# A change to a kernel

A Trainium2 kernel in Tile for eight cores. Each change is traced through the code before it is run; then its result is given, and at the end why.

## The inputs

From the reference program:

~~~python
kernel_name = 'mk_conv_preact_d2_conv_nhwc16_8150a6'
_drawn_inputs = setup_float32
def setup_float32(seed: int = 0):
    np.random.seed(seed)
    _w = jnp.asarray
    def _rec_inputs():
        import jax
        import jax.numpy as jnp
        _gk = jax.random.key(0)
        x = -7.109e-05 + 0.9999 * jax.random.normal(jax.random.fold_in(_gk, 1), (64, 256, 256, 16), jnp.float32)
        return x
    x = _rec_inputs()
    def _L0_conv_setup():
        import jax, jax.numpy as jnp
        import numpy as np
        from jax import lax
        N, H, W, C = (64, 256, 256, 16)
        O, K = (16, 3)
        key = jax.random.key(0)
        k_in, k_u, k_v, k_w = jax.random.split(key, 4)
        u = jax.random.normal(k_u, (O, K), dtype=jnp.float32) * np.sqrt(2.0 / (O + K)).astype(np.float32)
        v = jax.random.normal(k_v, (O, K), dtype=jnp.float32) * np.sqrt(2.0 / (O + K)).astype(np.float32)
        w = jax.random.normal(k_w, (O, C), dtype=jnp.float32) * np.sqrt(2.0 / (O + C)).astype(np.float32)
        b = jnp.zeros((O,), dtype=jnp.float32)
        inputs = jax.random.normal(k_in, (N, H, W, C), dtype=jnp.float32)
        return {'inputs': inputs, 'u': u, 'v': v, 'w': w, 'b': b}
    _L0_conv_all = _L0_conv_setup()
    _L0_conv_in = {k: v for k, v in _L0_conv_all.items() if k in ('u', 'v', 'w', 'b', )}
    del _L0_conv_all
    def _L1_conv_setup():
        import jax, jax.numpy as jnp
        import numpy as np
        from jax import lax
        N, H, W, C = (64, 256, 256, 16)
        O, K = (16, 3)
        key = jax.random.key(0)
        k_in, k_u, k_v, k_w = jax.random.split(key, 4)
        u = jax.random.normal(k_u, (O, K), dtype=jnp.float32) * np.sqrt(2.0 / (O + K)).astype(np.float32)
        v = jax.random.normal(k_v, (O, K), dtype=jnp.float32) * np.sqrt(2.0 / (O + K)).astype(np.float32)
        w = jax.random.normal(k_w, (O, C), dtype=jnp.float32) * np.sqrt(2.0 / (O + C)).astype(np.float32)
        b = jnp.zeros((O,), dtype=jnp.float32)
        inputs = jax.random.normal(k_in, (N, H, W, C), dtype=jnp.float32)
        return {'inputs': inputs, 'u': u, 'v': v, 'w': w, 'b': b}
    _L1_conv_all = _L1_conv_setup()
    _L1_conv_in = {k: v for k, v in _L1_conv_all.items() if k in ('u', 'v', 'w', 'b', )}
    del _L1_conv_all
    return {
        "x": x,
        "L0_conv_u": _L0_conv_in["u"],
        "L0_conv_v": _L0_conv_in["v"],
        "L0_conv_w": _L0_conv_in["w"],
        "L0_conv_b": _L0_conv_in["b"],
        "L1_conv_u": _L1_conv_in["u"],
        "L1_conv_v": _L1_conv_in["v"],
        "L1_conv_w": _L1_conv_in["w"],
        "L1_conv_b": _L1_conv_in["b"],
    }
def setup_float32(seed=0):
    import zlib
    import numpy as np
    out = dict(_drawn_inputs(seed))
    spreads = {'L0_conv_b': (0.0, 0.1), 'L1_conv_b': (0.0, 0.1)}
    factors = {}
    for name, (base, spread) in spreads.items():
        noise = np.random.default_rng([zlib.crc32(name.encode()), seed]).standard_normal(out[name].shape)
        drawn = base * np.exp(spread * noise) if base else spread * noise
        out[name] = jnp.asarray(drawn.astype(out[name].dtype))
    for name, factor in factors.items():
        out[name] = (out[name] * factor).astype(out[name].dtype)
    return out
def setup_inputs():
    return {k: jnp.asarray(v).astype(jnp.bfloat16) for k, v in setup_float32(0).items()}
~~~

## The kernel

This version passes the check below.

~~~python
from contextlib import ExitStack
import numpy as np
from concourse import mybir, bass
from concourse.libnrt import PhysicalAddress, get_dma_mask_from_physical, logical_to_physical_core_id
F32 = mybir.dt.float32
BF = mybir.dt.bfloat16
ALU = mybir.AluOpType
ACTF = mybir.ActivationFunctionType
POOL = mybir.EngineType.Pool
PERIODS = 9
def input_shard_spec():
    return {}
def _tables():
    p = np.arange(128)
    r, wi, c = p // 64, (p // 16) % 4, p % 16
    mc = (c[:, None] == np.arange(16)[None]).astype(np.float32)
    wo = np.arange(6) - 1
    mu = np.zeros((128, 3, 6), np.float32)
    for j in range(3):
        mu[:, j, :] = (wi[:, None] - wo[None] + 1) == j
    mv = np.zeros((128, 3, 3), np.float32)
    for i in range(3):
        for ro in range(2):
            mv[:, i, ro] = (r - ro + 1) == i
        mv[:, i, 2] = np.where(r == 0, i == 2, i == 0)
    mg = np.zeros((128, 2, 32), np.float32)
    for g in range(8):
        mg[:, :, g * 4 : g * 4 + 4] = ((c // 2) == g)[:, None, None]
    ident = np.eye(128, dtype=np.float32)
    return np.concatenate([a.reshape(128, -1) for a in (mc, mu, mv, mg, ident)], axis=1)
def kernel(tc, ins, outs):
    nc = tc.nc
    x, out = ins["x"], outs[0]
    ov = out[:].rearrange("n (p r) w c -> n p r (w c)", r=2)
    pid = nc.sync.partition_id()
    tab = _tables()
    tabd = nc.inline_tensor(tab, name="tables")
    groups = [list(range(8))]
    def image(k, r):
        if k < 4:
            return 8 * k + r
        if k < 8:
            return 31 + 7 * (k - 4) + r if r else None
        return {1: 61, 2: 62, 3: 63, 4: 60}.get(r)
    def image_index(k):
        if k < 4:
            return pid + 8 * k
        if k < 8:
            return pid + (31 + 7 * (k - 4))
        return (pid & 3) + 60
    with (
        tc.sbuf_pool(name="const", bufs=1) as const,
        tc.sbuf_pool(name="xp", bufs=1) as xp,
        tc.sbuf_pool(name="op", bufs=4) as op,
        tc.sbuf_pool(name="sm", bufs=2) as sm,
        tc.psum_pool(name="ptp", bufs=2) as ptp,
        tc.psum_pool(name="pcv", bufs=3) as pcv,
        ExitStack() as late,
    ):
        setup_pool = tc.sbuf_pool(name="setup", bufs=1)
        su = setup_pool.__enter__()
        nc.scalar.preload_act_table(ACTF.Sqrt)
        X = {}
        XB = [xp.tile([128, 2, 4096], BF, name=f"x{i}") for i in range(4)]
        def load(k, parts):
            X[k] = XB[k % 4]
            src = x[bass.ds(image_index(k), 1)].rearrange("n (p r) w c -> (n p) r (w c)", r=2)
            def go():
                n = 4096 // parts
                for h in range(parts):
                    nc.sync.dma_start(out=X[k][:, :, h * n : (h + 1) * n], in_=src[:, :, h * n : (h + 1) * n])
            if k < 4:
                go()
            else:
                with tc.If(pid > 0):
                    go()
        load(0, 4)
        T = su.tile([128, tab.shape[1]], F32, name="T")
        nc.scalar.dma_start(out=T[:], in_=tabd[:])
        us = su.tile([128, 2, 16, 3], BF, name="us")
        vs = su.tile([128, 2, 16, 3], BF, name="vs")
        ws = su.tile([128, 2, 16, 16], BF, name="ws")
        bs = su.tile([128, 2, 16], BF, name="bs")
        for L in range(2):
            for t, nm in ((us, "u"), (vs, "v"), (ws, "w")):
                src = ins[f"L{L}_conv_{nm}"][:, :].flatten().rearrange("(o f) -> o f", o=1)
                nc.scalar.dma_start(out=t[:, L].rearrange("p a b -> p (a b)"), in_=src.broadcast_to([128, src.shape[1]]))
            src = ins[f"L{L}_conv_b"][:].rearrange("(o f) -> o f", o=1)
            nc.scalar.dma_start(out=bs[:, L], in_=src.broadcast_to([128, 16]))
        for k in range(1, 4):
            load(k, 2)
        o = 0
        mc = T[:, o : o + 16]
        o += 16
        mu = T[:, o : o + 18].rearrange("p (j w) -> p j w", j=3)
        o += 18
        mv = T[:, o : o + 9].rearrange("p (i r) -> p i r", i=3)
        o += 9
        mgt = const.tile([128, 2, 32], F32, name="mgt")
        mg = mgt[:]
        nc.gpsimd.tensor_copy(out=mg, in_=T[:, o : o + 64].rearrange("p (s g) -> p s g", s=2))
        o += 64
        ident = const.tile([128, 128], BF, name="ident")
        nc.gpsimd.tensor_copy(out=ident[:], in_=T[:, o : o + 128])
        ones = const.tile([128, 128], BF, name="ones")
        nc.gpsimd.memset(ones[:], 1.0 / 128)
        onesf = const.tile([128, 128], F32, name="onesf")
        nc.gpsimd.memset(onesf[:], 1.0 / 512)
        epst = const.tile([128, 1], F32, name="epst")
        nc.gpsimd.memset(epst[:], 1e-5)
        sts = [const.tile([128, 2, 8, 4], F32, name=f"st{i}") for i in range(2)]
        for t in sts:
            nc.gpsimd.memset(t[:], 0.0)
        junk = const.tile([128, 2, 128, 2], BF, name="junk")
        XTs = [const.tile([128, 64, 132], BF, name=f"xt{i}") for i in range(2)]
        for xt in XTs:
            nc.gpsimd.memset(xt[:, :, 1:2], 0.0)
            nc.gpsimd.memset(xt[:, :, 130:131], 0.0)
        Ws, brow = [], []
        for L in range(2):
            wm = su.tile([128, 16, 16], F32, name="wm")
            nc.gpsimd.tensor_tensor(out=wm[:], in0=ws[:, L], in1=mc.unsqueeze(1).broadcast_to([128, 16, 16]), op=ALU.mult)
            A = su.tile([128, 16], F32, name="A")
            nc.vector.tensor_reduce(out=A[:], in_=wm[:], op=ALU.add, axis=mybir.AxisListType.X)
            U = su.tile([128, 6, 16], F32, name="U")
            V = su.tile([128, 3, 16], F32, name="V")
            for dst, m, src, n in ((U, mu, us, 6), (V, mv, vs, 3)):
                for j in range(3):
                    a = m[:, j, :].unsqueeze(2).broadcast_to([128, n, 16])
                    b = src[:, L, :, j].unsqueeze(1).broadcast_to([128, n, 16])
                    if j == 0:
                        nc.gpsimd.tensor_tensor(out=dst[:], in0=a, in1=b, op=ALU.mult)
                    else:
                        t = su.tile([128, 6, 16], F32, name="tmpw")
                        nc.gpsimd.tensor_tensor(out=t[:, :n], in0=a, in1=b, op=ALU.mult)
                        nc.gpsimd.tensor_tensor(out=dst[:], in0=dst[:], in1=t[:, :n], op=ALU.add)
            nc.gpsimd.tensor_tensor(out=V[:], in0=V[:], in1=A[:].unsqueeze(1).broadcast_to([128, 3, 16]), op=ALU.mult)
            W = const.tile([128, 3, 6, 16], BF, name=f"W{L}")
            for rr in range(3):
                nc.gpsimd.tensor_tensor(out=W[:, rr], in0=U[:], in1=V[:, rr].unsqueeze(1).broadcast_to([128, 6, 16]), op=ALU.mult)
            br = const.tile([128, 32, 16], BF, name=f"br{L}")
            nc.gpsimd.tensor_copy(out=br[:], in_=bs[:, L].unsqueeze(1).broadcast_to([128, 32, 16]))
            Ws.append(W)
            brow.append(br)
        setup_pool.__exit__(None, None, None)
        slp = late.enter_context(tc.sbuf_pool(name="sl", bufs=3, reuse_waits="tile"))
        NACT = 4
        def stat_ops(bn, st, xt, half, nact):
            v = xt[:].rearrange("p r (w c) -> p r w c", c=16)
            def one(g):
                src = v[:, :, half * 128 : (half + 1) * 128, 2 * g : 2 * g + 2]
                if g < 8 - nact:
                    nc.vector.bn_stats(out=bn[:, g, half, :], in_=src)
                else:
                    nc.scalar.activation(out=junk[:], in_=src, func=ACTF.Identity, scale=1.0 / 256, accum_out=st[:, 0, g, half : half + 1])
                    nc.scalar.activation(out=junk[:], in_=src, func=ACTF.Square, scale=1.0 / 16, accum_out=st[:, 1, g, half : half + 1])
            order = [g for p in zip(range(8 - nact), range(8 - nact, 8)) for g in p] if nact == 4 else list(range(8))
            return [lambda g=g: one(g) for g in order]
        def finish_stats(bn, st, nact):
            n = 8 - nact
            t = bn[:, :n].rearrange("p g h (e s) -> p (g h e) s", s=3)
            s0 = st[:, 0, :n].rearrange("p g k -> p (g k)")
            s1 = st[:, 1, :n].rearrange("p g k -> p (g k)")
            nc.vector.tensor_copy(out=s0, in_=t[:, :, 1])
            sq = sm.tile([128, 32], F32, name="sq")
            nc.vector.tensor_tensor(out=sq[:, : 4 * n], in0=t[:, :, 1], in1=t[:, :, 1], op=ALU.mult)
            nc.vector.scalar_tensor_tensor(out=s1, in0=t[:, :, 2], scalar=1.0 / 256, in1=sq[:, : 4 * n], op0=ALU.mult, op1=ALU.add)
            ps = ptp.tile([128, 2, 32], F32, name="pstat", tag="tp")
            nc.tensor.matmul(ps[:].rearrange("p a b -> p (a b)"), lhsT=onesf[:], rhs=st[:].rearrange("p a g b -> p (a g b)"), start=True, stop=True)
            pr = sm.tile([128, 2, 32], F32, name="pr")
            nc.vector.tensor_tensor(out=pr[:], in0=ps[:], in1=mg, op=ALU.mult)
            me = sm.tile([128, 2], F32, name="me")
            nc.vector.tensor_reduce(out=me[:], in_=pr[:], op=ALU.add, axis=mybir.AxisListType.X)
            var = sm.tile([128, 1], F32, name="var")
            nc.vector.scalar_tensor_tensor(out=var[:], in0=me[:, 0:1], scalar=me[:, 0:1], in1=me[:, 1:2], op0=ALU.mult, op1=ALU.subtract)
            nc.vector.tensor_scalar(out=var[:], in0=var[:], scalar1=-1.0, scalar2=0.0, op0=ALU.mult, op1=ALU.max)
            sd = sm.tile([128, 1], F32, name="sd")
            nc.scalar.activation(out=sd[:], in_=var[:], func=ACTF.Sqrt, bias=epst[:])
            rs = sm.tile([128, 1], F32, name="rs")
            nc.vector.reciprocal(out=rs[:], in_=sd[:])
            nb = sm.tile([128, 1], F32, name="nb")
            nc.vector.scalar_tensor_tensor(out=nb[:], in0=me[:, 0:1], scalar=-1.0, in1=rs[:], op0=ALU.mult, op1=ALU.mult)
            return rs, nb
        def transposes(i, xt, XT, rs, nb):
            tp = ptp.tile([128, 8, 128], BF, name="tp")
            for b in range(8):
                for r in range(2):
                    nc.tensor.transpose(out=tp[64 * r : 64 * r + 64, b], in_=xt[:, r, (8 * i + b) * 64 : (8 * i + b + 1) * 64], identity=ident[:])
            nc.scalar.activation(out=XT[:, 8 * i : 8 * i + 8, 2:130], in_=tp[:], func=ACTF.Identity, scale=rs[:], bias=nb[:])
        def conv(L, g, XT):
            ps = pcv.tile([128, 2, 512], F32, name="cps")
            W = Ws[L]
            for ro in range(2):
                nc.tensor.matmul(ps[:, ro], lhsT=ones[:], rhs=brow[L][:].rearrange("p a b -> p (a b)"), start=True, stop=False, skip_group_check=True)
            jobs = []
            for bi in range(-1, 9):
                b = 8 * g + bi
                if not 0 <= b < 64:
                    continue
                a, z = max(-1, -4 * bi), min(4, 31 - 4 * bi)
                jobs.append((b, (4 * bi + a) * 16, (4 * bi + z + 1) * 16, a + 1, z + 2))
            for b, c0, c1, a, z in jobs:
                for ro in range(2):
                    nc.tensor.matmul(ps[:, ro, c0:c1], lhsT=XT[:, b, 2:130], rhs=W[:, ro, a:z].rearrange("p a b -> p (a b)"), start=False, stop=False, skip_group_check=True)
            for n, (b, c0, c1, a, z) in enumerate(jobs):
                last = n == len(jobs) - 1
                nc.tensor.matmul(ps[:, 0, c0:c1], lhsT=XT[64:128, b, 1:129], rhs=W[64:128, 2, a:z].rearrange("p a b -> p (a b)"), start=False, stop=last, skip_group_check=True)
                nc.tensor.matmul(ps[:, 1, c0:c1], lhsT=XT[0:64, b, 3:131], rhs=W[0:64, 2, a:z].rearrange("p a b -> p (a b)"), start=False, stop=last, skip_group_check=True)
            return ps
        def gather(k, q, oc):
            senders = [r for r in range(1, 8) if image(k, r) is not None]
            slot = slp.tile([128, 7, 2, 1024], BF, name="slot")
            with tc.collective(replica_groups=groups, sems=1, shared_outs=[slot[:]], alternate_barrier_sems=True) as cc:
                for arm in tc.SwitchCoreId([POOL]):
                    rank = arm.logical % 8
                    base = arm.logical - rank
                    phys = [logical_to_physical_core_id(base + r, arm.node_id_4, trn_type="TRN2") for r in range(8)]
                    me = arm.pa.phys
                    if rank in senders:
                        pa = PhysicalAddress.from_phys(phys[0], node_id=arm.node_id_4)
                        cc.remote_dma(
                            slot[:, rank - 1],
                            oc[:],
                            remote_sem=cc.sems[0],
                            pid=pa.pnc,
                            routing_id=pa.rid,
                            dma_engine_mask=get_dma_mask_from_physical(me, phys[0]),
                        )
                    else:
                        cc.wait_entry_barrier(synchronizes=[slot[:]])
                        if rank == 0:
                            tot = sum(bin(get_dma_mask_from_physical(phys[r], me)).count("1") for r in senders)
                            cc.wait_inc(cc.sems[0], tot, acquire=[slot[:]])
            with tc.If(pid == 0):
                if image(k, 0) is not None:
                    nc.sync.dma_start(out=ov[image(k, 0), :, :, q * 1024 : (q + 1) * 1024], in_=oc[:])
                for r in senders:
                    nc.sync.dma_start(out=ov[image(k, r), :, :, q * 1024 : (q + 1) * 1024], in_=slot[:, r - 1])
        BN = {}
        def bnt(key):
            BN[key] = sm.tile([128, 8, 2, 6], F32, name=f"bn{key[1]}")
            return BN[key]
        def layer(L, k):
            XT = XTs[L]
            nact = NACT if L == 0 else 0
            norm = {}
            oc = {}
            def first():
                norm["s"] = finish_stats(BN.pop((k, L)), sts[L], nact)
                if L == 0:
                    bnt((k, 1))
                transposes(0, X[k], XT, *norm["s"])
            def step(g):
                if g < 7:
                    transposes(g + 1, X[k], XT, *norm["s"])
                ps = conv(L, g, XT)
                sl = slice(g * 512, (g + 1) * 512)
                if L == 0:
                    nc.vector.scalar_tensor_tensor(out=X[k][:, :, sl], in0=ps[:], scalar=0.0, in1=X[k][:, :, sl], op0=ALU.max, op1=ALU.add)
                    if g in (3, 7):
                        for f in stat_ops(BN[k, 1], sts[1], X[k], g // 4, 0):
                            f()
                else:
                    if g % 2 == 0:
                        oc["t"] = op.tile([128, 2, 1024], BF, name="oc")
                    o = oc["t"]
                    nc.vector.scalar_tensor_tensor(out=o[:, :, (g % 2) * 512 : (g % 2 + 1) * 512], in0=ps[:], scalar=0.0, in1=X[k][:, :, sl], op0=ALU.max, op1=ALU.add)
                    if g % 2 == 1:
                        gather(k, g // 2, o)
            return [first] + [lambda g=g: step(g) for g in range(8)]
        def stats0(k):
            bnt((k, 0))
            return stat_ops(BN[k, 0], sts[0], X[k], 0, NACT) + stat_ops(BN[k, 0], sts[0], X[k], 1, NACT)
        for f in stats0(0):
            f()
        for f in layer(0, 0):
            f()
        for f in stats0(1):
            f()
        for k in range(PERIODS):
            if 1 <= k and k + 3 < PERIODS:
                load(k + 3, 2)
            b = layer(1, k)
            a = layer(0, k + 1) if k + 1 < PERIODS else []
            s0 = stats0(k + 2) if k + 2 < PERIODS else []
            for i in range(max(len(a), len(b) + 1)):
                if i < len(a):
                    a[i]()
                if 1 <= i <= len(b):
                    b[i - 1]()
                for f in s0[2 * i : 2 * i + 2]:
                    f()
~~~

## The check

Each version is built for the chip and then run in the instruction-level simulator with its race detector on. The run must end, and the outputs must be finite and agree with the reference within bounds. A version can fail by a data race, a semaphore race, a deadlock, NaN or inf, wrong values, a read of memory that it has not written, or a refusal by the build. The simulator fills memory that was never written with NaN and refuses most reads of bytes that still belong to an earlier tile. Tile gives a tile its slot at its first write; tiles of one tag take their slots in the order in which the code first writes them, while other ready work may be reordered; a deadlock over slots is found when the kernel is built.

## Change 1, to the kernel above

~~~diff
--- before.py
+++ after.py
@@ -23,9 +23,9 @@
         for ro in range(2):
             mv[:, i, ro] = (r - ro + 1) == i
         mv[:, i, 2] = np.where(r == 0, i == 2, i == 0)
-    mg = np.zeros((128, 2, 32), np.float32)
+    mg = np.zeros((128, 2, 64), np.float32)
     for g in range(8):
-        mg[:, :, g * 4 : g * 4 + 4] = ((c // 2) == g)[:, None, None]
+        mg[:, :, g * 8 : g * 8 + 8] = ((c // 2) == g)[:, None, None]
     ident = np.eye(128, dtype=np.float32)
     return np.concatenate([a.reshape(128, -1) for a in (mc, mu, mv, mg, ident)], axis=1)
 def kernel(tc, ins, outs):
@@ -96,21 +96,18 @@
         o += 18
         mv = T[:, o : o + 9].rearrange("p (i r) -> p i r", i=3)
         o += 9
-        mgt = const.tile([128, 2, 32], F32, name="mgt")
+        mgt = const.tile([128, 2, 64], F32, name="mgt")
         mg = mgt[:]
-        nc.gpsimd.tensor_copy(out=mg, in_=T[:, o : o + 64].rearrange("p (s g) -> p s g", s=2))
-        o += 64
+        nc.gpsimd.tensor_copy(out=mg, in_=T[:, o : o + 128].rearrange("p (s g) -> p s g", s=2))
+        o += 128
         ident = const.tile([128, 128], BF, name="ident")
         nc.gpsimd.tensor_copy(out=ident[:], in_=T[:, o : o + 128])
         ones = const.tile([128, 128], BF, name="ones")
-        nc.gpsimd.memset(ones[:], 1.0 / 128)
+        nc.gpsimd.memset(ones[:], 1.0 / 64)
         onesf = const.tile([128, 128], F32, name="onesf")
         nc.gpsimd.memset(onesf[:], 1.0 / 512)
         epst = const.tile([128, 1], F32, name="epst")
         nc.gpsimd.memset(epst[:], 1e-5)
-        sts = [const.tile([128, 2, 8, 4], F32, name=f"st{i}") for i in range(2)]
-        for t in sts:
-            nc.gpsimd.memset(t[:], 0.0)
         junk = const.tile([128, 2, 128, 2], BF, name="junk")
         XTs = [const.tile([128, 64, 132], BF, name=f"xt{i}") for i in range(2)]
         for xt in XTs:
@@ -138,79 +135,110 @@
             W = const.tile([128, 3, 6, 16], BF, name=f"W{L}")
             for rr in range(3):
                 nc.gpsimd.tensor_tensor(out=W[:, rr], in0=U[:], in1=V[:, rr].unsqueeze(1).broadcast_to([128, 6, 16]), op=ALU.mult)
-            br = const.tile([128, 32, 16], BF, name=f"br{L}")
-            nc.gpsimd.tensor_copy(out=br[:], in_=bs[:, L].unsqueeze(1).broadcast_to([128, 32, 16]))
+            br = const.tile([128, 16], BF, name=f"br{L}")
+            nc.gpsimd.tensor_copy(out=br[:], in_=bs[:, L])
             Ws.append(W)
             brow.append(br)
         setup_pool.__exit__(None, None, None)
-        slp = late.enter_context(tc.sbuf_pool(name="sl", bufs=3, reuse_waits="tile"))
-        NACT = 4
-        def stat_ops(bn, st, xt, half, nact):
-            v = xt[:].rearrange("p r (w c) -> p r w c", c=16)
-            def one(g):
-                src = v[:, :, half * 128 : (half + 1) * 128, 2 * g : 2 * g + 2]
-                if g < 8 - nact:
-                    nc.vector.bn_stats(out=bn[:, g, half, :], in_=src)
-                else:
-                    nc.scalar.activation(out=junk[:], in_=src, func=ACTF.Identity, scale=1.0 / 256, accum_out=st[:, 0, g, half : half + 1])
-                    nc.scalar.activation(out=junk[:], in_=src, func=ACTF.Square, scale=1.0 / 16, accum_out=st[:, 1, g, half : half + 1])
-            order = [g for p in zip(range(8 - nact), range(8 - nact, 8)) for g in p] if nact == 4 else list(range(8))
-            return [lambda g=g: one(g) for g in order]
-        def finish_stats(bn, st, nact):
-            n = 8 - nact
-            t = bn[:, :n].rearrange("p g h (e s) -> p (g h e) s", s=3)
-            s0 = st[:, 0, :n].rearrange("p g k -> p (g k)")
-            s1 = st[:, 1, :n].rearrange("p g k -> p (g k)")
-            nc.vector.tensor_copy(out=s0, in_=t[:, :, 1])
-            sq = sm.tile([128, 32], F32, name="sq")
-            nc.vector.tensor_tensor(out=sq[:, : 4 * n], in0=t[:, :, 1], in1=t[:, :, 1], op=ALU.mult)
-            nc.vector.scalar_tensor_tensor(out=s1, in0=t[:, :, 2], scalar=1.0 / 256, in1=sq[:, : 4 * n], op0=ALU.mult, op1=ALU.add)
-            ps = ptp.tile([128, 2, 32], F32, name="pstat", tag="tp")
-            nc.tensor.matmul(ps[:].rearrange("p a b -> p (a b)"), lhsT=onesf[:], rhs=st[:].rearrange("p a g b -> p (a g b)"), start=True, stop=True)
-            pr = sm.tile([128, 2, 32], F32, name="pr")
-            nc.vector.tensor_tensor(out=pr[:], in0=ps[:], in1=mg, op=ALU.mult)
-            me = sm.tile([128, 2], F32, name="me")
-            nc.vector.tensor_reduce(out=me[:], in_=pr[:], op=ALU.add, axis=mybir.AxisListType.X)
-            var = sm.tile([128, 1], F32, name="var")
-            nc.vector.scalar_tensor_tensor(out=var[:], in0=me[:, 0:1], scalar=me[:, 0:1], in1=me[:, 1:2], op0=ALU.mult, op1=ALU.subtract)
-            nc.vector.tensor_scalar(out=var[:], in0=var[:], scalar1=-1.0, scalar2=0.0, op0=ALU.mult, op1=ALU.max)
-            sd = sm.tile([128, 1], F32, name="sd")
-            nc.scalar.activation(out=sd[:], in_=var[:], func=ACTF.Sqrt, bias=epst[:])
-            rs = sm.tile([128, 1], F32, name="rs")
-            nc.vector.reciprocal(out=rs[:], in_=sd[:])
-            nb = sm.tile([128, 1], F32, name="nb")
-            nc.vector.scalar_tensor_tensor(out=nb[:], in0=me[:, 0:1], scalar=-1.0, in1=rs[:], op0=ALU.mult, op1=ALU.mult)
-            return rs, nb
-        def transposes(i, xt, XT, rs, nb):
+        nearp = late.enter_context(tc.sbuf_pool(name="near", bufs=3, reuse_waits="tile"))
+        farp = late.enter_context(tc.sbuf_pool(name="far", bufs=3, reuse_waits="tile"))
+        class Stats:
+            def __init__(self, L, k, parts, nact):
+                self.xt, self.parts, self.nact, self.n = X[k], parts, nact, 8 - nact
+                self.e = 512 // parts
+                self.bn = sm.tile([128, 8, parts, 6], F32, name=f"bn{L}")
+                self.st = sm.tile([128, 2, 8, 2 * parts], F32, name=f"st{L}")
+                if nact:
+                    nc.gpsimd.memset(self.st[:, :, self.n :], 0.0)
+            def src(self, g, part):
+                w = 256 // self.parts
+                v = self.xt[:].rearrange("p r (w c) -> p r w c", c=16)
+                return v[:, :, part * w : (part + 1) * w, 2 * g : 2 * g + 2]
+            def dve(self, part):
+                return [lambda g=g: nc.vector.bn_stats(out=self.bn[:, g, part, :], in_=self.src(g, part)) for g in range(self.n)]
+            def act(self, part):
+                def one(g, f, i):
+                    c = 256.0 * 2 / self.parts
+                    w = 256 // self.parts
+                    nc.scalar.activation(
+                        out=junk[:, :, :w], in_=self.src(g, part), func=f, scale=1.0 / c if i == 0 else 1.0 / c**0.5,
+                        accum_out=self.st[:, i, g, part : part + 1],
+                    )
+                return [lambda g=g, i=i, f=f: one(g, f, i) for g in range(self.n, 8) for i, f in enumerate((ACTF.Identity, ACTF.Square))]
+            def p1(self):
+                n, m = self.n, self.n * 2 * self.parts
+                t = self.bn[:, :n].rearrange("p g h (e s) -> p (g h e) s", s=3)
+                s0 = self.st[:, 0, :n].rearrange("p g k -> p (g k)")
+                s1 = self.st[:, 1, :n].rearrange("p g k -> p (g k)")
+                nc.vector.tensor_copy(out=s0, in_=t[:, :, 1])
+                sq = sm.tile([128, 64], F32, name="sq")
+                nc.vector.tensor_tensor(out=sq[:, :m], in0=t[:, :, 1], in1=t[:, :, 1], op=ALU.mult)
+                nc.vector.scalar_tensor_tensor(out=s1, in0=t[:, :, 2], scalar=self.parts / 512.0, in1=sq[:, :m], op0=ALU.mult, op1=ALU.add)
+            def mm(self):
+                w = 16 * self.parts
+                self.ps = ptp.tile([128, 2, 64], F32, name="pstat", tag="tp")
+                rhs = self.st[:].rearrange("p a g b -> p (a g b)")
+                nc.tensor.matmul(self.ps[:].rearrange("p a b -> p (a b)")[:, : 2 * w], lhsT=onesf[:], rhs=rhs, start=True, stop=True)
+            def p2(self):
+                q = self.parts
+                pr = sm.tile([128, 2, 8, q * 2], F32, name=f"pr{q}")
+                psv = self.ps[:].rearrange("p a b -> p (a b)")[:, : 32 * q].rearrange("p (a g b) -> p a g b", a=2, g=8)
+                msk = mg.rearrange("p a (g b) -> p a g b", b=8)[:, :, :, : 2 * q]
+                self.me = sm.tile([128, 2], F32, name="me")
+                nc.vector.scalar_tensor_tensor(out=pr[:], in0=psv, scalar=2.0 / q, in1=msk, op0=ALU.mult, op1=ALU.mult)
+                nc.vector.tensor_reduce(out=self.me[:], in_=pr[:].rearrange("p a g b -> p a (g b)"), op=ALU.add, axis=mybir.AxisListType.X)
+                var = sm.tile([128, 1], F32, name="var")
+                me = self.me
+                nc.vector.scalar_tensor_tensor(out=var[:], in0=me[:, 0:1], scalar=me[:, 0:1], in1=me[:, 1:2], op0=ALU.mult, op1=ALU.subtract)
+                nc.vector.tensor_scalar(out=var[:], in0=var[:], scalar1=-1.0, scalar2=0.0, op0=ALU.mult, op1=ALU.max)
+                self.sd = sm.tile([128, 1], F32, name="sd")
+                nc.scalar.activation(out=self.sd[:], in_=var[:], func=ACTF.Sqrt, bias=epst[:])
+            def p3(self):
+                self.rs = sm.tile([128, 1], F32, name="rs")
+                nc.vector.reciprocal(out=self.rs[:], in_=self.sd[:])
+                self.nb = sm.tile([128, 1], F32, name="nb")
+                nc.vector.scalar_tensor_tensor(out=self.nb[:], in0=self.me[:, 0:1], scalar=-1.0, in1=self.rs[:], op0=ALU.mult, op1=ALU.mult)
+        ST = {}
+        def transposes(k, i):
             tp = ptp.tile([128, 8, 128], BF, name="tp")
             for b in range(8):
                 for r in range(2):
-                    nc.tensor.transpose(out=tp[64 * r : 64 * r + 64, b], in_=xt[:, r, (8 * i + b) * 64 : (8 * i + b + 1) * 64], identity=ident[:])
-            nc.scalar.activation(out=XT[:, 8 * i : 8 * i + 8, 2:130], in_=tp[:], func=ACTF.Identity, scale=rs[:], bias=nb[:])
-        def conv(L, g, XT):
-            ps = pcv.tile([128, 2, 512], F32, name="cps")
-            W = Ws[L]
-            for ro in range(2):
-                nc.tensor.matmul(ps[:, ro], lhsT=ones[:], rhs=brow[L][:].rearrange("p a b -> p (a b)"), start=True, stop=False, skip_group_check=True)
-            jobs = []
+                    nc.tensor.transpose(out=tp[64 * r : 64 * r + 64, b], in_=X[k][:, r, (8 * i + b) * 64 : (8 * i + b + 1) * 64], identity=ident[:])
+            return tp
+        def evacuate(L, k, i, tp):
+            s = ST[L, k]
+            nc.scalar.activation(out=XTs[L][:, 8 * i : 8 * i + 8, 2:130], in_=tp[:], func=ACTF.Identity, scale=s.rs[:], bias=s.nb[:])
+        def blocks(g):
             for bi in range(-1, 9):
                 b = 8 * g + bi
-                if not 0 <= b < 64:
-                    continue
-                a, z = max(-1, -4 * bi), min(4, 31 - 4 * bi)
-                jobs.append((b, (4 * bi + a) * 16, (4 * bi + z + 1) * 16, a + 1, z + 2))
-            for b, c0, c1, a, z in jobs:
+                if 0 <= b < 64:
+                    a, z = max(-1, -4 * bi), min(4, 31 - 4 * bi)
+                    yield b, (4 * bi + a) * 16, (4 * bi + z + 1) * 16, a + 1, z + 2
+        def conv_halves(L, g, ps):
+            W, XT = Ws[L], XTs[L]
+            br = brow[L][:].unsqueeze(1).broadcast_to([128, 32, 16])
+            nc.tensor.matmul(ps[:, 0], lhsT=ones[64:128, :], rhs=br[64:128], start=True, stop=False, skip_group_check=True)
+            nc.tensor.matmul(ps[:, 1], lhsT=ones[0:64, :], rhs=br[0:64], start=True, stop=False, skip_group_check=True)
+            for b, c0, c1, a, z in blocks(g):
+                nc.tensor.matmul(ps[:, 0, c0:c1], lhsT=XT[64:128, b, 1:129], rhs=W[64:128, 2, a:z].rearrange("p a b -> p (a b)"), start=False, stop=False, skip_group_check=True)
+                nc.tensor.matmul(ps[:, 1, c0:c1], lhsT=XT[0:64, b, 3:131], rhs=W[0:64, 2, a:z].rearrange("p a b -> p (a b)"), start=False, stop=False, skip_group_check=True)
+        def conv_main(L, g, ps):
+            W, XT = Ws[L], XTs[L]
+            jobs = list(blocks(g))
+            for n, (b, c0, c1, a, z) in enumerate(jobs):
                 for ro in range(2):
-                    nc.tensor.matmul(ps[:, ro, c0:c1], lhsT=XT[:, b, 2:130], rhs=W[:, ro, a:z].rearrange("p a b -> p (a b)"), start=False, stop=False, skip_group_check=True)
-            for n, (b, c0, c1, a, z) in enumerate(jobs):
-                last = n == len(jobs) - 1
-                nc.tensor.matmul(ps[:, 0, c0:c1], lhsT=XT[64:128, b, 1:129], rhs=W[64:128, 2, a:z].rearrange("p a b -> p (a b)"), start=False, stop=last, skip_group_check=True)
-                nc.tensor.matmul(ps[:, 1, c0:c1], lhsT=XT[0:64, b, 3:131], rhs=W[0:64, 2, a:z].rearrange("p a b -> p (a b)"), start=False, stop=last, skip_group_check=True)
-            return ps
+                    nc.tensor.matmul(ps[:, ro, c0:c1], lhsT=XT[:, b, 2:130], rhs=W[:, ro, a:z].rearrange("p a b -> p (a b)"), start=False, stop=n == len(jobs) - 1, skip_group_check=True)
+        def finish_layer(L, k, g, ps, oc):
+            sl = slice(g * 512, (g + 1) * 512)
+            o = X[k][:, :, sl] if L == 0 else oc[:, :, (g % 2) * 512 : (g % 2 + 1) * 512]
+            nc.vector.scalar_tensor_tensor(out=o, in0=ps[:], scalar=0.0, in1=X[k][:, :, sl], op0=ALU.max, op1=ALU.add)
+        turn = [0]
         def gather(k, q, oc):
             senders = [r for r in range(1, 8) if image(k, r) is not None]
-            slot = slp.tile([128, 7, 2, 1024], BF, name="slot")
-            with tc.collective(replica_groups=groups, sems=1, shared_outs=[slot[:]], alternate_barrier_sems=True) as cc:
+            halves = [[r for r in senders if r < 4], [r for r in senders if r >= 4]]
+            slots = [nearp.tile([128, 3, 2, 1024], BF, name="near"), farp.tile([128, 4, 2, 1024], BF, name="far")]
+            turn[0] += 1
+            with tc.collective(replica_groups=groups, sems=2, shared_outs=[s[:] for s in slots], stream=f"s{turn[0] % 3}", alternate_barrier_sems=True) as cc:
                 for arm in tc.SwitchCoreId([POOL]):
                     rank = arm.logical % 8
                     base = arm.logical - rank
@@ -218,75 +246,138 @@
                     me = arm.pa.phys
                     if rank in senders:
                         pa = PhysicalAddress.from_phys(phys[0], node_id=arm.node_id_4)
+                        h = rank // 4
                         cc.remote_dma(
-                            slot[:, rank - 1],
+                            slots[h][:, rank - (1 if h == 0 else 4)],
                             oc[:],
-                            remote_sem=cc.sems[0],
+                            remote_sem=cc.sems[h],
                             pid=pa.pnc,
                             routing_id=pa.rid,
                             dma_engine_mask=get_dma_mask_from_physical(me, phys[0]),
                         )
                     else:
-                        cc.wait_entry_barrier(synchronizes=[slot[:]])
+                        cc.wait_entry_barrier(synchronizes=[s[:] for s in slots])
                         if rank == 0:
-                            tot = sum(bin(get_dma_mask_from_physical(phys[r], me)).count("1") for r in senders)
-                            cc.wait_inc(cc.sems[0], tot, acquire=[slot[:]])
+                            for h in range(2):
+                                if halves[h]:
+                                    tot = sum(bin(get_dma_mask_from_physical(phys[r], me)).count("1") for r in halves[h])
+                                    cc.wait_inc(cc.sems[h], tot, acquire=[slots[h][:]])
+            def store(r, src):
+                nc.sync.dma_start(out=ov[image(k, r), :, :, q * 1024 : (q + 1) * 1024], in_=src)
             with tc.If(pid == 0):
                 if image(k, 0) is not None:
-                    nc.sync.dma_start(out=ov[image(k, 0), :, :, q * 1024 : (q + 1) * 1024], in_=oc[:])
+                    store(0, oc[:])
                 for r in senders:
-                    nc.sync.dma_start(out=ov[image(k, r), :, :, q * 1024 : (q + 1) * 1024], in_=slot[:, r - 1])
-        BN = {}
-        def bnt(key):
-            BN[key] = sm.tile([128, 8, 2, 6], F32, name=f"bn{key[1]}")
-            return BN[key]
-        def layer(L, k):
-            XT = XTs[L]
-            nact = NACT if L == 0 else 0
-            norm = {}
-            oc = {}
-            def first():
-                norm["s"] = finish_stats(BN.pop((k, L)), sts[L], nact)
-                if L == 0:
-                    bnt((k, 1))
-                transposes(0, X[k], XT, *norm["s"])
-            def step(g):
-                if g < 7:
-                    transposes(g + 1, X[k], XT, *norm["s"])
-                ps = conv(L, g, XT)
-                sl = slice(g * 512, (g + 1) * 512)
-                if L == 0:
-                    nc.vector.scalar_tensor_tensor(out=X[k][:, :, sl], in0=ps[:], scalar=0.0, in1=X[k][:, :, sl], op0=ALU.max, op1=ALU.add)
-                    if g in (3, 7):
-                        for f in stat_ops(BN[k, 1], sts[1], X[k], g // 4, 0):
-                            f()
-                else:
-                    if g % 2 == 0:
+                    store(r, slots[r // 4][:, r - (1 if r < 4 else 4)])
+        def slots():
+            A = [(0, k, g) for k in range(PERIODS) for g in range(8)]
+            B = [(1, k, g) for k in range(PERIODS) for g in range(8)]
+            seq = [(a, None) for a in A[:8]]
+            seq += [(None, None)] + [(None, b) for b in B[:2]]
+            seq += list(zip(A[8:14], B[2:8]))
+            seq += [(a, None) for a in A[14:19]]
+            rest = len(A) - 19
+            seq += list(zip(A[19:], B[8 : 8 + rest]))
+            seq += [(None, b) for b in B[8 + rest :]]
+            return seq
+        seq = slots()
+        where = {j: t for t, pair in enumerate(seq) for j in pair if j}
+        following = {}
+        for L in range(2):
+            line = sorted((j for j in where if j[0] == L), key=lambda j: j[1:])
+            following.update(zip(line, line[1:]))
+        first_evac = {}
+        for t, pair in enumerate(seq):
+            for L, k, g in filter(None, pair):
+                if g == 0:
+                    prev = where.get((L, k - 1, 7))
+                    first_evac[L, k] = t - 1
+        pend_dve, pend_act = [], []
+        def push(L, k, part):
+            s = ST[L, k]
+            d = first_evac[L, k]
+            pend_dve.extend((d, f) for f in s.dve(part))
+            pend_act.extend((d, f) for f in s.act(part))
+        def take(pend, t, n):
+            pend.sort(key=lambda x: x[0])
+            got = []
+            while pend and (len(got) < n or pend[0][0] <= t):
+                got.append(pend.pop(0)[1])
+            return got
+        def new_stats0(k):
+            if k < PERIODS:
+                ST[0, k] = Stats(0, k, 2, 4 if k else 3)
+                for part in range(2):
+                    push(0, k, part)
+        order = {mybir.EngineType.PE, mybir.EngineType.DVE, mybir.EngineType.Activation}
+        with tc.manual_schedule(engines=order):
+            tps, psums, oc = {}, {}, {}
+            s = ST[0, 0] = Stats(0, 0, 2, 3)
+            for part in range(2):
+                for f in s.dve(part):
+                    f()
+                for f in s.act(part):
+                    f()
+            s.p1()
+            s.mm()
+            s.p2()
+            s.p3()
+            tps[0, 0, 0] = transposes(0, 0)
+            evacuate(0, 0, 0, tps.pop((0, 0, 0)))
+            new_stats0(1)
+            loaded = 4
+            for t, pair in enumerate(seq):
+                now = [j for j in pair if j]
+                nxt = []
+                for L in range(2):
+                    cand = [j for j in (seq[t + 1] if t + 1 < len(seq) else ()) if j and j[0] == L and j[2] == 0]
+                    mine = [j for j in now if j[0] == L]
+                    if mine and mine[0][2] < 7:
+                        nxt.append(following[mine[0]])
+                    elif cand:
+                        nxt.append(cand[0])
+                starts = [j for j in nxt if j[2] == 0]
+                for j in starts:
+                    for f in take(pend_dve, t, 0):
+                        f()
+                    for f in take(pend_act, t, 0):
+                        f()
+                    ST[j[:2]].p1()
+                def prepare(js):
+                    for j in js:
+                        tps[j] = transposes(j[1], j[2])
+                    for j in js:
+                        evacuate(*j, tps.pop(j))
+                prepare([j for j in nxt if j not in starts])
+                for L, k, g in now:
+                    psums[L] = pcv.tile([128, 2, 512], F32, name="cps")
+                    conv_halves(L, g, psums[L])
+                for j in starts:
+                    ST[j[:2]].mm()
+                    ST[j[:2]].p2()
+                    ST[j[:2]].p3()
+                prepare(starts)
+                for L, k, g in now:
+                    conv_main(L, g, psums[L])
+                two = len(now) == 2
+                for f in take(pend_dve, t, 3 if two else 2):
+                    f()
+                for f in take(pend_act, t, 3 if two else 2):
+                    f()
+                for L, k, g in now:
+                    if L == 1 and g % 2 == 0:
                         oc["t"] = op.tile([128, 2, 1024], BF, name="oc")
-                    o = oc["t"]
-                    nc.vector.scalar_tensor_tensor(out=o[:, :, (g % 2) * 512 : (g % 2 + 1) * 512], in0=ps[:], scalar=0.0, in1=X[k][:, :, sl], op0=ALU.max, op1=ALU.add)
-                    if g % 2 == 1:
-                        gather(k, g // 2, o)
-            return [first] + [lambda g=g: step(g) for g in range(8)]
-        def stats0(k):
-            bnt((k, 0))
-            return stat_ops(BN[k, 0], sts[0], X[k], 0, NACT) + stat_ops(BN[k, 0], sts[0], X[k], 1, NACT)
-        for f in stats0(0):
-            f()
-        for f in layer(0, 0):
-            f()
-        for f in stats0(1):
-            f()
-        for k in range(PERIODS):
-            if 1 <= k and k + 3 < PERIODS:
-                load(k + 3, 2)
-            b = layer(1, k)
-            a = layer(0, k + 1) if k + 1 < PERIODS else []
-            s0 = stats0(k + 2) if k + 2 < PERIODS else []
-            for i in range(max(len(a), len(b) + 1)):
-                if i < len(a):
-                    a[i]()
-                if 1 <= i <= len(b):
-                    b[i - 1]()
-                for f in s0[2 * i : 2 * i + 2]:
-                    f()
+                    finish_layer(L, k, g, psums[L], oc.get("t"))
+                    if L == 0:
+                        parts = 4 if k == 0 else 2
+                        if (1, k) not in ST:
+                            ST[1, k] = Stats(1, k, parts, 2 if k == 0 else 0)
+                        if (g + 1) % (8 // parts) == 0:
+                            push(1, k, g * parts // 8)
+                        if g == 0:
+                            new_stats0(k + 1) if k else None
+                    else:
+                        if g % 2 == 1:
+                            gather(k, g // 2, oc["t"])
+                        if g == 7 and k + 4 < PERIODS:
+                            load(k + 4, 2)
~~~

### Trace

1. The hunks, in diff order.
 - `_tables`: `mg` grows to 2×64, eight columns per group.
 - Constants: `mgt` is [128,2,64], the `T` offsets shift, `ones` becomes 1/64, and the shared `sts` with their memsets go.
 - `br` becomes [128,16].
 - `sl` (7 slots ×3) becomes `near` (3) and `far` (4), each `bufs=3`.
 - The stats functions become a `Stats` class: per-use `bn{L}`/`st{L}` tiles in `sm`, split into `p1`, `mm`, `p2`, `p3`.
 - `transposes` is split from `evacuate`. `conv` is split into `conv_halves` (bias plus K=64 matmuls) and `conv_main`.
 - `gather`: two semaphores, two slot tiles, three streams.
 - The driver is a slot list `seq` under `tc.manual_schedule` for PE, DVE and Activation.

2. Table offsets: 16+18+9 = 43, then `mg` 128, then `ident` 128, 299 columns in all. The reads `T[:, o : o + 128]`, `o += 128`, then `ident` match. Closed.

3. SBUF per partition, because the total is near the limit.
 - `xp` 4×16384 = 65536; `op` 4×4096 = 16384; `XTs` 2×16896 = 33792.
 - Other const: 512+256+256+512+32+1024+2×576+2×32 = 3808.
 - `near` 3×12288 = 36864 and `far` 3×16384 = 49152, together 86016.
 - `sm` tags: bn0 384, bn1 768 (parts 4), st0 256, st1 512, sq 256, pr2 256, pr4 512, five small ones 160. That is 3104, ×2 = 6208.
 - Sum: 211744. The Trainium skill's SBUF page gives about 208 KiB usable, so about 1,100 bytes are left. The old total is 210400. It fits, narrowly. `setup` is closed before the slot pools open.

4. PSUM: `tp`/`pstat` share one tag, two banks (`pstat` is 512 B). `cps` is 3×2 banks. Eight in all.

5. `Stats` arithmetic. With parts 2, one bn entry covers 256 elements, and `scalar=self.parts / 512.0` is 1/256. With parts 4, an entry covers 128 and the factor is 1/128. On ACT, c is 256 or 128, so each accumulated sum equals the sum of the two bn entries for its part. The total needs division by 128×2×parts: 512 for parts 2, 1024 for parts 4. `onesf` gives 1/512 and `scalar=2.0 / q` gives 1 or 1/2. Correct.
 `msk` is [2,8,2q] out of b=8, the shape of `psv`. `junk[:, :, :w]` is [2,w,2], like `src`. `m` is at most 64 for `sq`.

6. Who writes all of `st` before `mm`? Groups below n are filled by `p1`. Groups from n up are zeroed by `nc.gpsimd.memset(self.st[:, :, self.n :], 0.0)`, and columns `part` are then overwritten by `accum_out`. With nact 0, n is 8 and `p1` fills everything. No unwritten byte is read.

7. The list `seq`, by hand.
 - t0–7: (0,0,g). t8: empty. t9–10: (1,0,0..1). t11–16: (0,1,0..5) with (1,0,2..7). t17–21: (0,1,6), (0,1,7), (0,2,0..2).
 - t22–74: (0,2,3) with (1,1,0), and onward with L0 eleven jobs ahead.
 - t75–85: (1,7,5)…(1,8,7).
 Starts: (1,0) at t8, (0,1) at t10, (0,2) at t18, (1,1) at t21. Then (0,k) falls at 2+8k and (1,k) at 13+8k, never in the same step.

8. Are all statistics emitted before a start? `first_evac` is t−1 of g=0, which is the start's step, and `take(pend_dve, t, 0)` drains every entry with `pend[0][0] <= t`. The last push of (1,0) comes at t7, before t8. For k≥1 it comes at 10+8k, before 13+8k. Parts: g=1,3,5,7 give 0..3 with parts 4; g=3,7 give 0,1 with parts 2. L0 statistics are drained before `finish_layer` alters X[k]. Holds.

9. Is X present in time? `load(k + 4, 2)` is traced at (1,k,7), t=21+8k for k≥1 and t16 for k=0, after that buffer's last reader. `Stats(0, k+4)` is made at (0,k+3,0), t=27+8k. The load comes first. Rank 0 skips loads from k=4 on and works on stale but written data that is never stored, because `image(k, 0)` is None.

10. XT halo. At conv g the largest block is 8g+8, from evacuation g+1. `following` puts g+1 in `nxt`, and `prepare` of non-starts precedes `conv_halves`. At a start, evacuation 0 of the next image writes blocks 0–7 between `conv_halves` and `conv_main` of g=7, which reads blocks 55–63. Disjoint. One step later blocks 8–15 are written and 0–8 read. Closed.

11. `rs`/`nb` have two buffers shared by both layers. First-write order: (0,0), (1,0), (0,1), (0,2), (1,1), (0,3), (1,2)… The third reuses (0,0), finished. (0,2) at t18 reuses (1,0), last evacuated at t15. (1,1) at t21 reuses (0,1), last evacuated at t17. After that the layers alternate, each replacing its own predecessor. (1,8) replaces (0,8), also finished. No use outlives its slot.

12. Could the fixed engine orders deadlock over slots? `prepare` transposes at most two `tp` tiles, then evacuates both, before `mm` asks for a third. `mm` waits for `p1`, earlier on DVE; `p2` waits for `mm`, which precedes `conv_main` on PE; evacuation waits for `p3`. `finish_layer` follows on DVE and frees `cps` before step t+1. Two `cps` are live at once, out of three. The `bn`/`st` tags advance one image at a time: `st0` for k+1 is made after (0,k) has done its `mm`. No cycle.

13. PSUM and row tiles. Bias: `ones[64:128, :]` with `br[64:128]` sums 64×1/64, which is exactly b, and starts the whole bank. Rows 64–127 write only `ps[:, 0]`, rows 0–63 only `ps[:, 1]`. The Trainium skill's PSUM page warns of two row tiles in one bank; here each half keeps its own bank. Full-array `conv_main` follows in order, and its last job carries `stop`.
 The rhs is a zero-step [64,32,16] against a 2-D output of 512. The element counts agree and the step is along the free dimension. Whether the builder insists on equal rank is not printed; a small risk remains.

14. `gather`. Rank 1–3 goes to `near[rank-1]` with `sems[0]`; rank 4–7 goes to `far[rank-4]` with `sems[1]`. `wait_inc` sums the same masks by half and acquires that half's tile. For k=8 the senders are 1–4, so the halves are [1,2,3] and [4]; only `far[:,0]` is stored. Other ranks wait the barrier on both tiles. Three streams match three slot buffers. How the builder allots barrier semaphores per stream is not printed; within the visible lines each wait has one set of increments.
 Could Pool hang? Rank 0's `wait_inc` needs only data computed from earlier loads, and the `st` memsets depend on nothing later.

15. Weighing. No certain fault was found. The riskiest new access is evacuation into `XTs` ahead of `conv_main`, closed by the block ranges of `blocks(g)`. The `rs` slots close by the alternation in step 11. Residual risks are the stream semaphores, the operand rank in the bias matmul and the margin of about 1,100 bytes. The forecast is a pass.

Verdict before the run: it passes the check (chance of passing: 69 in 100).

### Result

The version passed the check.

## Why change 1 passed

A near version deadlocked:

~~~text
concourse.bass_interp.DeadlockException: Deadlock detected!
Tile st0_4605 (needed by I-4606, InstMemset from kernel.py::152) is waiting for a slot of tag 'st0' (without tag= or offset=, a tile's tag is its name) of pool 'sm' (bufs=2); all of that tag's slots are held by st0_1800, st0_289.
Tile pstat_962 (needed by I-963, InstMatmult from kernel.py::181) is waiting for a slot of tag 'tp' of pool 'ptp' (bufs=2); all of that tag's slots are held by tp_928, tp_945.
If the tiles on a line above must be live at the same time, raise bufs= for their tag or give some of them another tag.
[cut]
~~~

From that version to this one:

~~~diff
--- before.py
+++ after.py
@@ -239,5 +239,5 @@
             slots = [nearp.tile([128, 3, 2, 1024], BF, name="near"), farp.tile([128, 4, 2, 1024], BF, name="far")]
             turn[0] += 1
-            with tc.collective(replica_groups=groups, sems=2, shared_outs=[s[:] for s in slots], stream=f"s{turn[0] % 3}") as cc:
+            with tc.collective(replica_groups=groups, sems=2, shared_outs=[s[:] for s in slots], stream=f"s{turn[0] % 3}", alternate_barrier_sems=True) as cc:
                 for arm in tc.SwitchCoreId([POOL]):
                     rank = arm.logical % 8
@@ -274,5 +274,5 @@
             B = [(1, k, g) for k in range(PERIODS) for g in range(8)]
             seq = [(a, None) for a in A[:8]]
-            seq += [(None, b) for b in B[:2]]
+            seq += [(None, None)] + [(None, b) for b in B[:2]]
             seq += list(zip(A[8:14], B[2:8]))
             seq += [(a, None) for a in A[14:19]]
@@ -344,15 +344,18 @@
                         f()
                     ST[j[:2]].p1()
-                for j in nxt:
-                    tps[j] = transposes(j[1], j[2])
+                def prepare(js):
+                    for j in js:
+                        tps[j] = transposes(j[1], j[2])
+                    for j in js:
+                        evacuate(*j, tps.pop(j))
+                prepare([j for j in nxt if j not in starts])
+                for L, k, g in now:
+                    psums[L] = pcv.tile([128, 2, 512], F32, name="cps")
+                    conv_halves(L, g, psums[L])
                 for j in starts:
                     ST[j[:2]].mm()
                     ST[j[:2]].p2()
                     ST[j[:2]].p3()
-                for j in nxt:
-                    evacuate(*j, tps.pop(j))
-                for L, k, g in now:
-                    psums[L] = pcv.tile([128, 2, 512], F32, name="cps")
-                    conv_halves(L, g, psums[L])
+                prepare(starts)
                 for L, k, g in now:
                     conv_main(L, g, psums[L])
~~~

The place most likely to break was the two-slot `tp` tag under fixed engine orders, since `pstat` shares it with the transposes.

The near version's message names that tag: `pstat_962` waits while `tp_928` and `tp_945` hold both slots. Its lines ran `for j in nxt:` over `transposes`, then `mm()`, and evacuated only afterwards. At a step with one start and one ongoing layer, two `tp` tiles were live when `mm` asked for a third. Their releases are evacuations placed later, behind the `Sqrt` of `p2` in the fixed Activation order, and that `Sqrt` waits for `mm`; the start's own evacuation also needs `rs` and `nb` from `p3`, which needs that `pstat`. The `st0` line is a further tile stuck behind the same stop, likely a consequence.

This version writes `prepare([j for j in nxt if j not in starts])`, which transposes and evacuates the ongoing layer first. Then come `mm`, `p2`, `p3`, then `prepare(starts)`. At most one ongoing tile precedes `mm` at a start, and it is already queued for evacuation. The rule, that a tag has only its `bufs` slots, comes from the message.

The empty pair `(None, None)` matters too: it puts the start of (1,0) in a step after (0,0,7), so its last `push` at g=7 and the final X update precede `p1`.

The trace in hindsight. The forecast was right. Step 12 decided it: evacuations of running layers precede `mm`. Step 8 covers the added empty slot.

Step 7, "L0 eleven jobs ahead", holds: (0,2,3) is job 19 and (1,1,0) is job 8. The sums of steps 3, 4 and 5 recount correctly.

Step 14 is false where it weighs rank 0's `wait_inc` as an instruction that itself could hang Pool: by default `cc.wait_inc` executes nothing on Pool. Its account of stream barriers rested on lines not printed.

The pass settles, for the checker, the rank of the broadcast bias operand, the SBUF margin and the semaphores. The row-tile concern of step 13 on a chip is not run.

To carry over. When a manual engine order lets several tiles share one tag, count the tiles live at each new first write, and where they already hold all `bufs` slots, check that at least one holder's releasing instruction stands before that write rather than behind it.
